# A change to a kernel

A Trainium2 kernel in raw Bass. Each change is traced through the code before it is run; then its result is given, and at the end why.

## The inputs

From the reference program:

~~~python
kernel_name = 'mk_lm_tower_d2_tok_ids768_r4_55d991'
~~~

The reference program's inputs, by name, type and shape:

~~~text
x: int32 [32, 128]
mask_BS_i1_0: int32 [32, 128]
L0_tok_tok_w: float32 [30522, 192]
L0_tok_pos_w: float32 [128, 192]
L0_tok_type_w: float32 [2, 192]
L0_tok_gamma: float32 [192]
L0_tok_beta: float32 [192]
L0_attn_Wq: float32 [192, 192]
L0_attn_Wk: float32 [192, 192]
L0_attn_Wv: float32 [192, 192]
L0_ffn_phi: float32 [64, 16, 192]
L0_ffn_ln_g: float32 [64, 192]
L0_ffn_ln_b: float32 [64, 192]
L0_ffn_w1: float32 [64, 192, 384]
L0_ffn_b1: float32 [64, 384]
L0_ffn_w2: float32 [64, 384, 192]
L0_ffn_b2: float32 [64, 192]
L1_attn_w_qkv: float32 [576, 192]
L1_attn_w_proj: float32 [192, 192]
L1_attn_b_proj: float32 [192]
L1_ffn_router_w: float32 [192, 8]
L1_ffn_w1: float32 [8, 192, 768]
L1_ffn_b1: float32 [8, 768]
L1_ffn_w2: float32 [8, 768, 192]
L1_ffn_b2: float32 [8, 192]
~~~

## The kernel

This version passes the check below. Parts that the changes do not touch are left out, as marked.

~~~python
from contextlib import ExitStack
import concourse.bass as bass
from concourse import mybir
import numpy as np
F32 = mybir.dt.float32
F32R = mybir.dt.float32r
I32 = mybir.dt.int32
ALU = mybir.AluOpType
ACT = mybir.ActivationFunctionType
AX_X = mybir.AxisListType.X
ds = bass.ds
P = 128
NB = 32
D = 192
DR = D - P
GB = 4
NG = NB // GB
NE0 = 64
SP_E = 16
NS = NE0 * SP_E
NC = NS // P
# ... lines 22 to 26 left out
CAP = P * NB // NE1
# ... lines 28 to 65 left out
def keep_busy(pe, T, out, n):
    for _ in range(n):
        pe.matmul(out, T["spare"][:, 0:P], T["spare"][:], start=True, stop=True)
# ... lines 69 to 101 left out
def tower_program(nc, ins, out):
    with ExitStack() as ctx:
        al = Alloc(nc, ctx)
        T = {}
        T["ident"] = al.sb("ident", [P, P])
        T["h_wide"] = al.sb("h_all_and_logits", [P, NB, D + NE1])
# ... lines 108 to 111 left out
        T["bank"] = ctx.enter_context(nc.psum_tensor("bank", [P, 8, 512], F32))
        T["xs"] = nc.dram_tensor("slot_sums", [NS, NB, 1 + D], F32, kind="Internal").ap()
        T["lg"] = nc.dram_tensor("slot_logits", [NB, P, NC, P], F32, kind="Internal").ap()
        T["nm_rows"] = nc.dram_tensor("token_neg_max_rows", [NB, P], F32, kind="Internal").ap()
        T["nm"] = al.sb("token_neg_max", [P, NB])
        T["ys"] = nc.dram_tensor("slot_outputs", [NS, NB, D], F32, kind="Internal").ap()
# ... lines 118 to 122 left out
        with ExitStack() as c1:
            small = ExpertLoads(Alloc(nc, c1), al, "e0", NE0, H0, T["xs"].rearrange("s b d -> (s b) d"),
                                ins["w1_0"], ins["b1_0"], ins["w2_0"], (ins["ln_g"], ins["ln_b"]))
            with ExitStack() as c2:
# ... lines 127 to 131 left out
                for n, shape in (("M", [P, 2, D]), ("Wv", [P, 2, D]),
                                 ("causal", [P, P]), ("pos0", [P, D]), ("dtype", [P, D]),
                                 ("maskf", [P, NB]), ("gamma", [P, D]), ("beta", [P, D]),
                                 ("phiT0", [P, NS]), ("phiT1", [P, NS])):
                    T[n] = a2.sb(n, shape)
                T["ids"] = a2.sb("ids", [P, NB], I32)
                T["phi_norm"] = a2.sb("phi_norm", [P, 2, SP_E])
                tower_sems = tower_phase(nc, ins, T, small)
            with ExitStack() as c3:
                early = CombineLoads(Alloc(nc, c3), al, T, ins)
                expert_phase(nc, T, "e0", small, T["ys"].rearrange("s b d -> (s b) d"), ins["b2_0"], ACT.Gelu, al,
                             then=early)
# ... lines 144 to 234 left out
        turn_blocks(pe, banks[0], banks[1], self.rows[u], ident, self.turned)
    def first_take(self, act, banks):
        act.wait_ge(self.small_in, 16 * 7)
        for k, c in enumerate((4 * P, 2 * P)):
            act.wait_ge(self.turned, k + 1)
            act.activation(self.xf[:, k, 0:c], banks[k][:, 0:c], ACT.Identity, bias=self.lnb[:, k, 0:1],
                           scale=self.lng[:, k, 0:1]).then_inc(self.x_taken, 1)
    def first_round(self, act):
        act.wait_ge(self.x_taken, 2)
        act.activation(self.xhi[0][:, 0, :], self.xf[:, 0, :], ACT.Copy)
        round_rest(act, self.xst[0], self.xf[:, 1, 0:2 * P]).then_inc(self.x_hi_ready, 1)
    def first_w1_hi(self, dve):
        dve.wait_ge(self.w1_in[0], 48)
        dve.tensor_copy(self.w1hi[0][:], self.w1raw[0][:]).then_inc(self.w1_hi_ready, 1)
    def first_w1_lo(self, dve):
        dve.wait_ge(self.w1_hi_ready, 1)
        dve.tensor_tensor(self.w1lo[0][:], self.w1raw[0][:], self.w1hi[0][:].bitcast(F32), ALU.subtract
                          ).then_inc(self.w1_split, 1)
    def first_split(self, dve):
        dve.wait_ge(self.x_hi_ready, 1)
        dve.tensor_tensor(self.xlo[0][:], self.xf[:, 0, :], self.xhi[0][:, 0, :].bitcast(F32), ALU.subtract)
        less_rounded(dve, self.xst[0], self.xf[:, 1, 0:2 * P]).then_inc(self.x_split, 1)
    def second_take(self, dve, banks):
        dve.wait_ge(self.small_in, 16 * 7)
        wait_apart(dve, self.x_split, 1)
        for k, c in enumerate((4 * P, 2 * P)):
            dve.wait_ge(self.turned, 2 + k + 1)
            dve.tensor_scalar(self.xf[:, k, 0:c], banks[k][:, 0:c], self.lng[:, k, 1:2], self.lnb[:, k, 1:2],
                              ALU.mult, ALU.add).then_inc(self.x_taken, 1)
    def load_first_weights(self, sp):
        self.load_small(sp)
        for u in range(2):
            self.load_w1(sp, u, u)
            self.load_w2(sp, u, u)
class CombineLoads:
    def __init__(self, sb_of, sem_of, T, ins):
        sb, sem = sb_of.sb, sem_of.sem
        self.T, self.ins = T, ins
        self.lg = [sb(f"slot_logits{u}", [P, NC, P]) for u in range(2)]
        self.nmb = [sb(f"token_neg_max_rows{u}", [P, P]) for u in range(2)]
        self.Wraw, self.R = sb("Wqkv", [P, 2, 3 * D]), sb("router", [P, 2, NE1])
        self.Whi, self.Wlo = [sb(f"Wqkv_and_router_{n}", [P, 2, 3 * D + NE1], F32R) for n in ("hi", "lo")]
        self.WpT, self.R_in, self.WpT_in = sb("WprojT_two_parts", [P, 2, 2 * P]), sem("router_in"), sem("WprojT_in")
        self.cos, self.sin = sb("rope_cos", [P, 2 * D]), sb("rope_sin", [P, 2 * D])
        self.rank, self.numbers = sb("rank", [P, NE1]), sb("token_numbers", [P, NB])
        self.cT = sb("combineT", [P, NC, P])
        self.W_in, self.tables_in, self.router_in = sem("qkv_weights_in"), sem("attn1_tables_in"), sem("rank_in")
        self.lg_in = [sem(f"slot_logits_in{u}") for u in range(2)]
        self.W_hi_ready, self.W_split = sem("W_hi_ready"), sem("W_split")
        self.C_ready, self.C_exp = sem("C_ready"), sem("C_exp")
        self.Wp = sb("Wproj_and_router_two_parts", [P, 2, D + NE1])
        self.slots = [sb(f"slot_outputs_then_w1_part{k}", [P, NC * (D + 1)]) for k in range(2)]
        self.ysb = [w[:].rearrange("p (c d) -> p c d", c=NC) for w in self.slots]
        self.ys_in, self.ones_set = [sem(f"slot_out_in{u}") for u in range(2)], sem("ones_set")
        self.ys_last_in = [sem(f"last_slots_out_in{u}") for u in range(2)]
    def load_logits(self, sp, b):
        sp.dma_start(self.lg[b % 2][:], self.T["lg"][b]).then_inc(self.lg_in[b % 2], 16)
        sp.dma_start(self.nmb[b % 2][:], self.T["nm_rows"][b, :].partition_broadcast(P)).then_inc(self.lg_in[b % 2], 16)
    def load_outputs(self, sp, b, chunks, done):
        ys = self.T["ys"][:, b, :].rearrange("(c p) d -> p c d", p=P)
        sp.dma_start(self.ysb[b % 2][:, chunks, 0:D], ys[:, chunks, :]).then_inc(done[b % 2], 16)
    def first_outputs(self, sp, stored):
        for u in range(2):
# ... lines 298 to 313 stand in the diff
        for k, rows in ((0, slice(0, P)), (1, slice(0, DR)), (1, slice(DR, P))):
            sp.dma_start(self.Wraw[rows, k, :], ins["Wqkv"][0:P] if k == 0 else ins["Wqkv"][P:D]).then_inc(self.W_in, 16)
        for u in range(3):
            sp.wait_ge(self.T["kept_stored"][u], 16 * ((NG * NC // 2 + 2 - u) // 3))
        sp.wait_ge(self.T["nm_stored"], 16)
        for b in range(2):
            self.load_logits(sp, b)
        self.first_outputs(sp, stored)
        sp.dma_start(self.cos[:], ins["cos"]).then_inc(self.tables_in, 16)
        sp.dma_start(self.sin[:], ins["sin"]).then_inc(self.tables_in, 16)
        sp.dma_start(self.Wp[:, :, 0:D], ins["Wproj"]).then_inc(self.tables_in, 16)
        sp.dma_start(self.WpT[:, 0, :], ins["WprojT"][0:P]).then_inc(self.WpT_in, 16)
        sp.dma_start(self.WpT[0:DR, 1, :], ins["WprojT"][P:D]).then_inc(self.WpT_in, 16)
        for c, rows, of in ((0, slice(0, P), slice(0, P)), (1, slice(0, DR), slice(P, D)), (1, slice(DR, P), slice(P, D))):
            sp.dma_start(self.R[rows, c, :], ins["router"][of]).then_inc(self.R_in, 16)
        sp.dma_start(self.rank[:], ins["rank"].partition_broadcast(P)).then_inc(self.router_in, 16)
        sp.dma_start(self.numbers[:], ins["numbers"]).then_inc(self.router_in, 16)
    def scalar(self, act):
        act.wait_ge(self.W_in, 48)
        act.activation(self.Whi[:, :, 0:3 * D], self.Wraw[:], ACT.Copy).then_inc(self.W_hi_ready, 1)
        act.wait_ge(self.C_ready, 1)
        act.activation(self.cT[:], self.lg[0][:], ACT.Exp).then_inc(self.C_exp, 1)
    def gpsimd(self, pool):
        for u in range(2):
            pool.memset(self.ysb[u][:, :, D:], 1.0).then_inc(self.ones_set, 1)
    def vector(self, dve):
        dve.wait_ge(self.lg_in[0], 32)
        dve.tensor_tensor(self.lg[0][:], self.lg[0][:], self.nmb[0][:].unsqueeze(1).broadcast_to([P, NC, P]), ALU.add
                          ).then_inc(self.C_ready, 1)
        dve.wait_ge(self.W_hi_ready, 1)
        dve.tensor_tensor(self.Wlo[:, :, 0:3 * D], self.Wraw[:], self.Whi[:, :, 0:3 * D].bitcast(F32), ALU.subtract
                          ).then_inc(self.W_split, 1)
def tower_phase(nc, ins, T, small):
    with ExitStack() as ctx:
        al = Alloc(nc, ctx)
        sb, sem = al.sb, lambda n: al.sem(f"tower_{n}")
        bank, ident, h, half = T["bank"], T["ident"], T["h"], T["half"]
        ids = T["ids"]
        maski, type0, type1 = sb("maski", [P, NB], I32), sb("type0", [P, D]), sb("type1", [P, D])
        WqT0, WqT1 = sb("WqT0", [P, D + DR]), sb("WqT1", [DR, D + DR])
        Mhi, Mlo = sb("M_hi", [P, 2, P], F32R), sb("M_lo", [P, 2, P], F32R)
        M_rest = sb("M_rest_hi_and_lo", [P, 2, 2 * DR], F32R)
        Wvhi, Wvlo = sb("Wv_hi", [P, 2, D], F32R), sb("Wv_lo", [P, 2, D], F32R)
        M_hi_ready, M_split, Wv_hi_ready, Wv_split = sem("M_hi_ready"), sem("M_split"), sem("Wv_hi_ready"), sem("Wv_split")
        WkT0, WkT1 = sb("WkT0", [P, D]), sb("WkT1", [DR, D])
        half16 = sb("minus_half16", [P, SP_E])
        q_repeated = sem("q_columns_repeated")
        ids_in, tables_in, qk_in, wv_in, phi_in = (sem(n) for n in (
            "ids_in", "tables_in", "qk_in", "wv_in", "phi_in"))
        gathered = [sem(f"rows_gathered{g}") for g in range(NG)]
        consts, zeroed, qk_product, M_ready = sem("pool_constants"), sem("zeroed"), sem("qk_product"), sem("M_ready")
        phi_squares, phi_powed = sem("phi_squares"), sem("phi_powed")
        phi_scaled, phi_hi_ready, phi_ready = sem("phi_scaled"), sem("phi_hi_ready"), sem("phi_ready")
        vector_steps = sem("vector_steps")
        typed, xn = sb("typed", [P, GB, D]), small.rows_wide[0]
        st6, mv = sb("ln_stats", [P, GB, 6]), sb("ln_mean_var", [P, GB, 2])
        ve, rs = sb("ln_var_eps", [P, GB]), sb("ln_rstd", [P, GB])
        evar, erstd, xn_ready = sem("emb_var_ready"), sem("emb_rstd_ready"), sem("xn_ready")
        xT_done, xT_took = sem("xT_product"), sem("xT_took")
        xT = small.xf
        xThi, xTlo = small.xhi[0], small.xlo[0]
        xTboth, xT_hi_ready, xT_split = small.xst[0], sem("xT_hi_ready"), sem("xT_split")
        qT0, qT1 = sb("qT0", [P, GB * P]), sb("qT1_two_parts", [P, GB * P])
# ... lines 377 to 392 left out
        stage = sb("slot_stage", [P, 3, GB, 1 + D])
# ... lines 394 to 396 left out
        stored = T["sums_stored"]
# ... lines 398 to 403 left out
        nm_rows = sb("token_max_rows", [NB, P])
# ... lines 405 to 412 left out
        def run_maxes(n):
            return n // NC * (NC - 1) + n % NC
        def kept_columns(n):
            return kept[:, n // 2 % 3, :, n % 2, :]
        def each_slot(slot):
            def group(g):
                return g if 0 <= g < NG else None
            def column(n):
                return n if 0 <= n < NG * NC else None
            for t in range(NG + 3):
                for s in range(NC):
                    n = (t - 3) * NC + s + 3
                    slot(t, s, group(t), group(t - 1), group(t - 2), column(n), column(n - 1), column(n - 2),
                         group(t - 4))
        with nc.Block() as block:
            @block.sync
            def _(sp):
# ... lines 430 to 447 left out
                def slot(t, s, e, a, x, n0, n1, n2, f):
                    if n0 is not None and n0 % 2:
                        g, c = divmod(n0 - 1, NC)
# ... lines 451 to 453 left out
                    if n2 is not None:
                        g, c = divmod(n2, NC)
                        sp.wait_ge(stage_ready, n2 + 1)
                        sp.dma_start(T["xs"][c * P:(c + 1) * P, g * GB:(g + 1) * GB, :],
                                     stage[:, n2 % 3, :, :]).then_inc(stored[n2 % 3], 16)
                    if t == LAST and s == 0:
                        for g in range(NG - 3, NG):
                            sp.wait_ge(stored[g * NC % 3], 16 * (g * NC // 3 + 1))
# ... lines 462 to 515 left out
            def _(dve):
# ... lines 517 to 600 left out
                def slot_input(x, s):
# ... lines 602 to 604 left out
                    if s == 1:
                        dve.wait_ge(xrstd, x + 1)
                        past(dve, sums_done, NC * (x - 2))
# ... lines 608 to 622 left out
                def running_max(n):
                    d, c = divmod(n, NC)
# ... lines 625 to 640 left out
                def phi_normed(k):
                    dve.wait_ge(phi_powed, k + 1)
                    phi = T[f"phiT{k}"][:].rearrange("d (n p) -> d n p", p=SP_E)
                    dve.tensor_tensor(phi, phi, T["phi_norm"][:, k:k + 1, :].broadcast_to([P, NE0, SP_E]),
# ... lines 645 to 711 left out
                dve.memset(zero[:, :, 1:2], float(NB * P)).then_inc(zeroed, 1)
# ... lines 713 to 719 left out
            def _(act):
# ... lines 721 to 740 left out
                def evict(e_before, e, a, x, s):
# ... lines 742 to 753 left out
                    if s == 3 and x is not None:
                        past(act, logits, NC * (x - 1))
                        take(x3T_done, 2 * x + 1, T["x_hi"][x % 2][:], b5, x_hi_took)
                    if s == 4 and x is not None:
                        past(act, logits, NC * (x - 1))
# ... lines 759 to 785 left out
                def take_sums(n):
                    act.wait_ge(sums_done, n + 1)
                    past(act, stored[n % 3], 16 * (n // 3))
                    act.activation(stage[:, n % 3, :, :].rearrange("p (k j) d -> p k j d", k=2), U,
# ... lines 790 to 816 left out
                act.activation(nm_rows[:], b5[0:NB, 0:P], ACT.Copy).then_inc(nm_rows_ready, 1)
            @block.tensor
            def _(pe):
                idle_bank = bank[:, 2, :]
                pe.wait_ge(T["spare_set"], 1)
                keep_busy(pe, T, idle_bank, 14)
# ... lines 823 to 827 left out
                keep_busy(pe, T, idle_bank, 48)
# ... lines 829 to 892 left out
                def turn_max(f):
                    pe.wait_ge(run_max_ready, (f + 1) * (NC - 1))
# ... lines 895 to 899 left out
                def logits_of(n):
                    d, c = divmod(n, NC)
# ... lines 902 to 919 left out
                def slot_sums(n):
                    pe.wait_ge(disp_ready, n + 1)
                    past(pe, stage_ready, n)
                    for j in range(GB):
                        last = pe.matmul(U[:, j // 2, j % 2, :], disp[:, n % 2, j * P:(j + 1) * P],
                                         x3[n // NC % 3][:, j, 0:1 + D], start=True, stop=True)
                    last.then_inc(sums_done, 1)
                def slot(t, s, e, a, x, n0, n1, n2, f):
                    if (a == 0 and s != 1) or (a == 1 and s in (0, 2, 4)):
                        keep_busy(pe, T, idle_bank, 6 if (s, a) in ((0, 0), (5, 0), (0, 1)) else 3)
# ... lines 930 to 961 left out
                pe.transpose(b5[0:NB, 0:P], T["nm"][:], ident[:]).then_inc(nm_turned, 1)
                keep_busy(pe, T, bank[:, 6, :], 6)
# ... lines 964 to 970 left out
def expert_phase(nc, T, name, L, dst, b2, act_fn, sem_of, routed_to=None, then=None):
# ... lines 972 to 975 left out
    with ExitStack() as ctx:
        sb = lambda n, *a: Alloc(nc, ctx).sb(f"{name}_{n}", *a)
        sem = lambda n: sem_of.sem(f"{name}_{n}")
        bank, ident = T["bank"], T["ident"]
# ... lines 980 to 992 left out
        stage = [sb(f"stage{u}", [P, 4, D]) for u in range(2)]
        ysum = [sb(f"ysum{u}", [P, 4, D]) for u in range(2)] if routed else stage
# ... lines 995 to 999 left out
        hf, loaded = sb("h_full", [P, MT, 512]), sb("table_loaded", [P, 1])
        rows_in, w1_in, w2_in, small_in = L.rows_in, L.w1_in, L.w2_in, L.small_in
        b2_in, stored = [sem(f"b2_in{u}") for u in range(2)], [sem(f"stored{u}") for u in range(2)]
        w1_hi_ready, w1_split = L.w1_hi_ready, L.w1_split
        act_steps = sem("act_steps")
        w1_done, w2_done = sem("w1_product"), sem("w2_product")
        acted, y_added = sem("acted"), sem("y_added")
        if routed:
            tags = [sb(f"tags{u}", [P, 4, TAG]) for u in range(2)]
            numbers = [sb(f"token_numbers{u}", [P, 4, 1], I32) for u in range(2)]
            tags_in, gated = [sem(f"tags_in{u}") for u in range(2)], sem("gated")
        def f32(ap):
            return ap.bitcast(F32)
        def hbank(u, m):
            return bank[:, 2 + (u * MT + m) % 2, :]
        def in_quarters(n):
            return routed and isinstance(n, int) and n == n_exp - 1
        def quarter(j):
            return bank[:, 4 + j, 0:D]
        def ybank(u):
            return bank[:, 4 + 2 * u:6 + 2 * u, 0:2 * D]
        def each_pair(eng, turn):
            turn(0)
            with eng.Fori(1, turns - 2) as i:
                turn(i)
            turn(turns - 2)
            turn(turns - 1)
        with nc.Block() as block:
            @block.sync
            def _(sp):
                def load_rows(n, u):
                    if ln is not None:
                        past(sp, normed, n - 1)
                        L.load_sums(sp, n, u)
                        return
                    past(sp, turned, 2 * (n - 1))
                    L.load_rows(sp, n, u)
                def load_w1(n, u):
                    past(sp, w1_split, n - 1)
                    L.load_w1(sp, n, u)
                def load_w2(n, u):
                    past(sp, w2_done, halves * (n - 1))
                    L.load_w2(sp, n, u)
                def turn(i):
                    for u in range(2):
                        n = i * 2 + u
                        if ln is not None and (not isinstance(n, int) or n + 4 < n_exp):
                            load_rows(n + 4, u)
                        if not isinstance(n, int) or n + 3 < n_exp:
                            load_w1(n + 3, 1 - u)
                        if ln is None and (not isinstance(n, int) or n + 4 < n_exp):
                            load_rows(n + 4, u)
                        if not isinstance(n, int) or n + 2 < n_exp:
                            load_w2(n + 2, u)
                if routed:
                    load_rows(2, 0)
                load_w1(2, 0)
                if routed:
                    load_rows(3, 1)
                if not routed:
                    for k in range(3):
                        sp.wait_ge(T["sums_stored"][k], 16 * ((NG * NC + 2 - k) // 3))
                    sp.wait_ge(T["xm_filled"], 16 * NE1 * CAP // (4 * P))
# ... lines 1063 to 1069 stand in the diff
            if ln is not None:
                @block.gpsimd
                def _(pool):
                    def turn(i):
                        for u in range(2):
                            n = i * 2 + u
                            pool.wait_ge(var_ready, n + 1)
                            past(pool, normed, n - 1)
                            pool.tensor_tensor(rs[u][:], ve[u][:], half[:], ALU.pow).then_inc(rstd_ready, 1)
                    with pool.Fori(1, turns - 1) as i:
                        turn(i)
                    turn(turns - 1)
                    then.gpsimd(pool)
            if routed:
                @block.gpsimd
                def _(pool):
                    def turn(i):
                        for u in range(2):
                            n = i * 2 + u
                            for j in range(4):
                                if in_quarters(n):
                                    wait_apart(pool, gated, 2 * n + j + 1)
                                elif j % 2 == 0:
                                    wait_apart(pool, gated, 2 * n + j // 2 + 1)
                                pool.indirect_dma_start(
                                    out=routed_to,
                                    out_offset=bass.IndirectOffsetOnAxis(ap=numbers[u][:, j, :], axis=0),
                                    in_=ysum[u][:, j, :], in_offset=None, bounds_check=NB * P - 1,
                                    oob_is_err=False, compute_op=ALU.add).then_inc(stored[u], 16)
                    each_pair(pool, turn)
            @block.tensor
            def _(pe):
                def turn_rows(n, u):
                    if ln is not None:
                        pe.wait_ge(normed, n + 1)
                    else:
                        pe.wait_ge(rows_in[u], 48 * (n // 2 + 1) if isinstance(n, int) else (n - u) * 24 + 48)
                    if routed:
                        past(pe, x_split, n)
                    else:
                        past(pe, x_taken, 2 * n)
                    turn_blocks(pe, bank[:, 0, :], bank[:, 1, :], rows[u], ident, turned)
                def turn(i):
                    for u in range(2):
                        n = i * 2 + u
                        begun = 2 if routed and isinstance(n, int) and n == 0 else 0
                        pe.wait_ge(w1_split, n + 1)
                        if begun:
                            pe.wait_ge(x_hi_ready, 1)
                            for m in range(begun):
                                ms = slice(m * P, (m + 1) * P)
                                pe.matmul(hbank(u, m), w1hi[u][:, 0, ms], xhi[u][:, 0, :], start=True, stop=False)
                                pe.matmul(hbank(u, m), w1lo[u][:, 0, ms], xhi[u][:, 0, :], start=False, stop=False)
                        pe.wait_ge(x_split, n + 1)
                        for m in range(begun):
                            ms = slice(m * P, (m + 1) * P)
                            pe.matmul(hbank(u, m), w1hi[u][:, 0, ms], xlo[u][:], start=False, stop=False)
                            pe.matmul(hbank(u, m), w1hi[u][:, 1, ms], xst[u][:], start=False, stop=False)
                            pe.matmul(hbank(u, m), w1lo[u][:, 1, ms], xst[u][:], start=False, stop=True
                                      ).then_inc(w1_done, 1)
                        if begun:
                            turn_rows(1, 1)
# ... lines 1132 to 1142 left out
                        past(pe, y_added, halves * (n if in_quarters(n) else n - 1))
# ... lines 1144 to 1154 left out
                if routed:
                    idle_bank = bank[:, 7, :]
                    keep_busy(pe, T, idle_bank, 7)
                    turn_rows(0, 0)
                    keep_busy(pe, T, idle_bank, 5)
                each_pair(pe, turn)
                if not routed:
                    keep_busy(pe, T, hbank(0, 0), 8)
            @block.scalar
            def _(act):
# ... lines 1165 to 1175 left out
                def round_turned(n, u):
                    act.wait_ge(turned, 2 * n + 1)
                    past(act, w1_done, (n - 1) * MT)
                    act.activation(xhi[u][:, 0, :], bank[:, 0, :], ACT.Copy).then_inc(x_hi_ready, 1)
                    act.wait_ge(turned, 2 * n + 2)
                    round_rest(act, xst[u], bank[:, 1, 0:2 * P]).then_inc(x_hi_ready, 1)
                def take_x(n, u):
                    if routed:
                        round_turned(n, u)
                        return
                    for k, c in enumerate((4 * P, 2 * P)):
                        act.wait_ge(turned, 2 * n + k + 1)
                        past(act, x_split, n)
                        act.activation(xf[:, k, 0:c], bank[:, k, 0:c], ACT.Identity, bias=lnb[:, k, ds(n, 1)],
                                       scale=lng[:, k, ds(n, 1)]).then_inc(x_taken, 1)
                    round_x(n, u)
                def round_x(n, u):
                    act.wait_ge(x_taken, 2 * n + 2)
                    past(act, w1_done, (n - 1) * MT)
                    act.activation(xhi[u][:, 0, :], xf[:, 0, :], ACT.Copy)
                    round_rest(act, xst[u], xf[:, 1, 0:2 * P]).then_inc(x_hi_ready, 1)
                def send(n, u):
                    if routed:
                        past(act, gated, 2 * (n - 1))
                        parts = 4 if in_quarters(n) else 2
                        for k in range(parts):
                            js = slice(k * 4 // parts, (k + 1) * 4 // parts)
                            act.wait_ge(y_added, 2 * n + k + 1)
                            act.activation(stage[u][:, js, :], ysum[u][:, js, :], act_fn).then_inc(act_steps, 1)
                    else:
                        act.wait_ge(y_added, n + 1)
                        act.dma_start(dst[ds(n * 512, 512), :].rearrange("(p j) d -> p j d", j=4),
                                      stage[u][:]).then_inc(stored[u], 16)
                def turn(i):
                    for u in range(2):
                        n = i * 2 + u
                        ahead = not routed and isinstance(n, int) and n == 0
                        if not ahead and (not isinstance(n, int) or (2 if routed else 1) <= n + 1 < n_exp):
                            w1_hi(n + 1, 1 - u, i + u)
                        if in_quarters(n):
                            load_tags(n, u)
                            send(n - 1, 1 - u)
                        for m in range(MT):
                            act.wait_ge(w1_done, n * MT + m + 1)
                            act.activation(hf[:, m, :], hbank(u, m), act_fn,
                                           bias=b1s[:, m, ds(n, 1)]).then_inc(acted, 1)
                            if routed and isinstance(n, int) and n == 0 and m == 1:
                                take_x(1, 1)
                            if m == (1 if routed else MT - 1) and not in_quarters(n) and (
                                    not isinstance(n, int) or n > 0):
                                send(n - 1, 1 - u)
                        if ahead:
                            round_x(1, 1)
                            w1_hi(1, 1, 0)
                        if routed and not in_quarters(n):
                            load_tags(n, u)
                        if not isinstance(n, int) or n + 1 < n_exp:
                            load_b2(n + 1, 1 - u)
                        if not isinstance(n, int) or n + 2 < n_exp:
                            take_x(n + 2, u)
                load_b2(0, 0)
                act.activation(loaded[:], T["half"][:, 0:1], act_fn)
                if routed:
                    act.wait_ge(small_in, 16)
                    take_x(0, 0)
# ... lines 1241 to 1246 stand in the diff
                def split_x(n, u):
                    if routed:
                        dve.wait_ge(x_hi_ready, 2 * n + 1)
                        dve.tensor_tensor(xlo[u][:], bank[:, 0, :], f32(xhi[u][:, 0, :]), ALU.subtract)
                        dve.wait_ge(x_hi_ready, 2 * n + 2)
                        less_rounded(dve, xst[u], bank[:, 1, 0:2 * P]).then_inc(x_split, 1)
                        return
                    dve.wait_ge(x_hi_ready, n + 1)
                    dve.tensor_tensor(xlo[u][:], xf[:, 0, :], f32(xhi[u][:, 0, :]), ALU.subtract)
                    less_rounded(dve, xst[u], xf[:, 1, 0:2 * P]).then_inc(x_split, 1)
                def w1_lo(n, u):
                    dve.wait_ge(w1_hi_ready, n + 1)
                    dve.tensor_tensor(w1lo[u][:], w1raw[u][:], f32(w1hi[u][:]), ALU.subtract).then_inc(w1_split, 1)
                def slot_stats(n, u):
                    wait_apart(dve, rows_in[u], 16 * (n // 2 + 1) if isinstance(n, int) else (n - u) * 8 + 16)
                    st = Steps(dve, ln_steps, n, 9)
                    s = weights_of(sums[u])
                    for j in range(4):
                        st.did(dve.bn_stats(st6[:, j, :], features_of(sums[u], j)))
                    st.did(dve.scalar_tensor_tensor(eps_s2[u][:].rearrange("p (i two) -> p i two", two=2), s, EPS, s,
                                                    ALU.mult, ALU.mult))
                    st.wait_apart()
                    for j in range(4):
                        st.did(dve.bn_aggr(mv[u][:, j, :], st6[:, j, :]))
                    st.wait()
                    dve.tensor_tensor(ve[u][:], mv[u][:, :, 1], eps_s2[u][:], ALU.add).then_inc(var_ready, 1)
                def slot_norm(n, u):
                    dve.wait_ge(rstd_ready, n + 1)
                    past(dve, turned, 2 * (n - 1))
                    for j in range(4):
                        last = dve.tensor_scalar(rows[u][:, j, :], features_of(sums[u], j), mv[u][:, j, 0:1],
                                                 rs[u][:, j:j + 1], ALU.subtract, ALU.mult)
                    last.then_inc(normed, 1)
                def turn(i):
                    for u in range(2):
                        n = i * 2 + u
                        if ln is not None and isinstance(n, int) and n == 0:
                            slot_stats(2, 0)
                            slot_norm(2, 0)
                        if not isinstance(n, int) or n + 1 < n_exp:
                            split_x(n + 1, 1 - u)
                        if not isinstance(n, int) or (2 if routed else 1) <= n + 1 < n_exp:
                            w1_lo(n + 1, 1 - u)
                        if ln is not None and (not isinstance(n, int) or n + 3 < n_exp):
                            slot_stats(n + 3, 1 - u)
                            slot_norm(n + 3, 1 - u)
                        if routed and (not isinstance(n, int) or n > 0):
                            gate(n - 1, 1 - u, i - 1 + u)
                        if then is not None and isinstance(n, int) and n == n_exp - 1:
                            then.vector(dve)
                        dve.wait_ge(b2_in[u], 16 * (i + 1))
                        past(dve, stored[u], (64 if routed else 16) * i)
                        y_out = ysum[u][:].rearrange("p (a c) d -> p a c d", a=2)
                        y_in = ybank(u).rearrange("p a (c d) -> p a c d", c=2)
                        if in_quarters(n):
                            dve.wait_ge(tags_in[u], 16 * (i + 1))
                            dve.tensor_copy(numbers[u][:], tags[u][:, :, 1:2])
                            for j in range(4):
                                dve.wait_ge(w2_done, 2 * n + j + 1)
                                dve.tensor_tensor(ysum[u][:, j, :], quarter(j), b2s[u][:], ALU.add
                                                  ).then_inc(y_added, 1)
                                dve.wait_ge(act_steps, 2 * n + j + 1)
                                dve.tensor_scalar(ysum[u][:, j, :], stage[u][:, j, :], tags[u][:, j, 0:1], None, ALU.mult
                                                  ).then_inc(gated, 1)
                            continue
                        for k in range(halves):
                            part = slice(k * (2 // halves), (k + 1) * (2 // halves))
                            dve.wait_ge(w2_done, halves * n + k + 1)
                            dve.tensor_tensor(y_out[:, part], y_in[:, part], b2s[u][:].unsqueeze(1).unsqueeze(1)
                                              .broadcast_to([P, 2 // halves, 2, D]), ALU.add).then_inc(y_added, 1)
                def gate(n, u, i):
                    dve.wait_ge(tags_in[u], 16 * (i + 1))
                    dve.tensor_copy(numbers[u][:], tags[u][:, :, 1:2])
                    for k in range(2):
                        js = slice(2 * k, 2 * k + 2)
                        dve.wait_ge(act_steps, 2 * n + k + 1)
                        dve.tensor_tensor(ysum[u][:, js, :], stage[u][:, js, :],
# ... lines 1324 to 1327 left out
def combine_phase(nc, ins, T, out, early, large, sem_of):
    with ExitStack() as ctx:
        al = Alloc(nc, ctx)
        sb, sem = al.sb, sem_of.sem
        bank, ident, h, half = T["bank"], T["ident"], T["h"], T["half"]
        lg, nmb, cT, Whi, Wlo = early.lg, early.nmb, early.cT, early.Whi, early.Wlo
        cos, sin, rank, numbers = early.cos, early.sin, early.rank, early.numbers
        ysb = early.ysb
# ... lines 1336 to 1381 left out
        NPAIR = NB // 2
        def combine_weights(b):
            return lg[1][:] if b == 1 else cT[:]
        def each_turn(turn):
            def batch(b):
                return b if 0 <= b < NB else None
# ... lines 1388 to 1390 left out
            for t in range(NB + 5):
                turn(t, t % 2, batch(t + 1), batch(t), batch(t - 1), batch(t - 2), batch(t - 3),
                     pair(4, t), pair(5, t), pair(6, t))
        with nc.Block() as block:
            @block.sync
            def _(sp):
# ... lines 1397 to 1401 left out
                def load_outputs(b):
                    past(sp, S["Y_done"], b - 1)
                    early.load_outputs(sp, b, slice(0, NC), ys_in)
                for u in range(2):
                    sp.wait_ge(early.stored[u], 16 * NE0 // 2)
                def turn(t, u, n, y, q, a, p, r, z, w):
                    if 2 <= t + 1 < NB:
                        load_outputs(t + 1)
                    if t + 2 < NB:
                        load_logits(t + 2)
                    if t == NB - 4:
                        large.load_first_weights(sp)
                    if 0 <= t - 4 < NB:
# ... lines 1415 to 1420 left out
                sp.wait_ge(out_stored, 16 * NB)
# ... lines 1422 to 1426 left out
                for u in range(2):
                    pool.memset(vs[u][:], 0.0).then_inc(S["values_padded"], 1)
                def scatter(w, j):
                    pool.indirect_dma_start(
                        out=T["xm"], out_offset=bass.IndirectOffsetOnAxis(ap=to_i[w % 3][:, j:j + 1], axis=0),
                        in_=x5[w % 3][:, j, :], in_offset=None, bounds_check=NE1 * CAP - 1,
                        oob_is_err=False).then_inc(scattered[w % 3], 16)
                def powers4(y):
                    pool.wait_ge(S["ln4_var"], y + 1)
                    pool.tensor_tensor(rs4[:], ve[:, 0:1], half[:, 0:1], ALU.pow).then_inc(S["ln4_rstd"], 1)
                    if y == 0:
                        pool.wait_ge(S["half_set"], 1)
                    past(pool, S["v_took"], y - 3)
                    pool.tensor_tensor(std4[:, y % 4:y % 4 + 1], ve[:, 0:1], plus_half[:], ALU.pow
                                       ).then_inc(S["ln4_std"], 1)
                def rsqrt5(p):
                    pool.wait_ge(S["ln5_var"], p + 1)
                    past(pool, S["router_exped"], p // 2 - 1)
                    pool.tensor_tensor(rs5[:, p % 4:p % 4 + 1], ve[:, 1:2], half[:, 0:1], ALU.pow
                                       ).then_inc(S["ln5_rstd"], 1)
                def turn(t, u, n, y, q, a, p, r, z, w):
                    if w is not None:
                        pool.wait_ge(S["placed"], w + 1)
                        pool.wait_ge(S["numbered"], w + 1)
                        scatter(w, 0)
                    if y is not None:
                        powers4(y)
                    if p is not None:
                        rsqrt5(p)
                    if w is not None:
                        scatter(w, 1)
                    if t == 1:
                        pool.memset(upto[:], 1.0).then_inc(S["pool_tables"], 1)
                        pool.wait_ge(S["pool_tables"], 1)
                        pool.affine_select(out=upto[:], in_=upto[:], compare_op=ALU.is_ge, fill=0.0, base=0,
                                           pattern=[[1, P]], channel_multiplier=-1).then_inc(S["pool_tables"], 1)
                    if z is not None:
                        if z == 0:
                            pool.wait_ge(router_in, 32)
                        past(pool, scattered[z % 3], 32 * (z // 3))
                        pool.tensor_copy(x5[z % 3][:, :, 1:2], numbers[:, 2 * z:2 * z + 2].unsqueeze(2)
                                         ).then_inc(S["numbered"], 1)
                each_turn(turn)
            @block.tensor
            def _(pe):
                def sum_router():
                    pe.wait_ge(early.R_in, 48)
                    pe.wait_ge(S["ones_table"], 1)
                    matmuls(pe, R_sums, [(ones[:], early.R[:, 0, :]), (ones[0:DR], early.R[0:DR, 1, :])]
                            ).then_inc(S["R_summed"], 1)
                def project_router():
                    pe.wait_ge(early.WpT_in, 32)
                    pe.wait_ge(S["R_centred"], 1)
                    for g in range(2):
                        gs = slice(g * P, (g + 1) * P)
                        last = matmuls(pe, WpR[:, g, :], [(early.WpT[:, 0, gs], Rc[:, 0, :]),
                                                          (early.WpT[0:DR, 1, gs], Rc[0:DR, 1, :])])
                    last.then_inc(S["WpR_done"], 1)
                def outputs_of(y, u):
                    pe.wait_ge(ys_in[u], 16 * (y // 2 + 1))
                    pe.wait_ge(S["C_exp"], y + 1)
                    past(pe, S["h2_ready"], y)
                    if y > 1:
# ... lines 1490 to 1496 stand in the diff
                    last.then_inc(S["Y_done"], 1)
                def heads_of(o, c, done):
                    matmuls(pe, o, [
                        (x4hi[:, 0:P], Whi[:, 0, c]), (x4hi[:, 0:P], Wlo[:, 0, c]), (x4lo[:], Whi[:, 0, c]),
                        (x4both[:], Whi[:, 1, c]), (x4both[:], Wlo[:, 1, c])]).then_inc(S[done], 1)
                def turn(t, u, n, y, q, a, p, r, z, w):
                    if t > NB:
                        keep_busy(pe, T, bank[:, 0, :], 2 if t == NB + 2 else 6)
                    if y is not None:
                        if y == 0:
                            keep_busy(pe, T, bank[:, 6, :], 2)
                            pe.wait_ge(S["ones_set"], 2)
                            outputs_of(0, 0)
                            sum_router()
                            outputs_of(1, 1)
                        elif y > 1:
                            outputs_of(y, u)
                    if q is not None:
                        if q == 0:
                            project_router()
                            pe.wait_ge(S["W_split"], 1)
                        pe.wait_ge(S["x4_split"], q + 1)
                        past(pe, S["qk_took"], q)
                        heads_of(bank[:, 2, 0:2 * D], slice(0, 2 * D), "qk_done")
                    if p is not None:
                        if p == 0:
                            pe.wait_ge(tables_in, 48)
                            pe.wait_ge(S["WpR_took"], 1)
                        pe.wait_ge(S["o_ready"], p + 1)
                        matmuls(pe, projected, [(oT[:, g * P:(g + 1) * P], Wp[:, g, :]) for g in range(2)]
                                ).then_inc(S["p_done"], 1)
                    if a is not None:
                        for k in range(3):
                            pe.wait_ge(S["S_exp"], 4 * a + 2 + k)
                            for m in range(4):
                                s, g = divmod(k * 4 + m, 3)
                                last = pe.transpose(bank[:, 4 + k, m * P:(m + 1) * P], pr[:, s, g, :], ident[:])
                            last.then_inc(S["pT_done"], 1)
                    if z is not None:
                        pe.wait_ge(S["S_exp"], 4 * (NB if a is None else a + 1))
                        past(pe, S["counts_read"], z)
                        if z == 0:
                            pe.wait_ge(S["pool_tables"], 2)
                        pe.wait_ge(S["chosen"], z + 1)
                        matmuls(pe, bank[:, 7, 0:P], [(upto[:], onehot_wide[:]), (ones[:], so_far_wide[:])]
                                ).then_inc(S["counted"], 1)
                    if q is not None:
                        if q == 0:
                            keep_busy(pe, T, bank[:, 4, :], 6)
                        pe.wait_ge(S["rope_ready"], q + 1)
                        for k in (0, 1):
                            if k == 1:
                                past(pe, S["h3_ready"], q - 1)
                            for g in range(3):
                                last = pe.transpose(
                                    bank[:, 2 - k, g * P:(g + 1) * P],
                                    qk[:, k * NH + 4 * g:k * NH + 4 * g + 4, :].rearrange("p a d -> p (a d)"),
                                    ident[:])
                        last.then_inc(S["qkT_done"], 1)
                    if q is not None:
                        past(pe, S["v_took"], q)
                        if q == 0:
                            pe.wait_ge(S["R_split"], 1)
# ... lines 1560 to 1566 left out
                    if a is not None:
                        past(pe, S["v_took"], min(a + 1, NB))
# ... lines 1569 to 1587 left out
                    if a is not None:
                        past(pe, S["qk_took"], min(t, NB))
# ... lines 1590 to 1592 left out
                        if t > NB:
                            keep_busy(pe, T, bank[:, 0, :], 3)
# ... lines 1595 to 1602 left out
                keep_busy(pe, T, bank[:, 0, :], 28)
            @block.scalar
            def _(act):
# ... lines 1606 to 1633 left out
                def turn(t, u, n, y, q, a, p, r, z, w):
# ... lines 1635 to 1643 left out
                    if z is not None and t != NB + 1:
# ... lines 1645 to 1665 left out
                    if a is not None:
                        past(act, S["v_done"], min(a + 2, NB))
# ... lines 1668 to 1670 left out
                    if z is not None and t == NB + 1:
                        exp_logits(z)
                    if t == NB + 1:
# ... lines 1674 to 1680 left out
            def _(dve):
                st = Steps(dve, steps)
                def less_max(b, chunks=slice(0, NC)):
# ... lines 1684 to 1687 left out
                    if chunks.stop == NC:
# ... lines 1689 to 1725 left out
                def turn(t, u, n, y, q, a, p, r, z, w):
# ... lines 1727 to 1764 left out
                    if n is not None and t >= 2:
                        less_max(n, slice(0, NC // 2))
# ... lines 1767 to 1846 left out
                    if n is not None and t >= 1:
                        less_max(n, slice(0 if t == 1 else NC // 2, NC))
# ... lines 1849 to 1865 left out
                    if t == NB + 4:
# ... lines 1867 to 1873 left out
def host_layout(inputs):
    a = {k: np.asarray(v) for k, v in inputs.items()}
    return {
# ... lines 1877 to 1884 left out
        "numbers": np.ascontiguousarray(np.arange(NB * P, dtype=np.float32).reshape(NB, P).T),
# ... lines 1886 to 1909 left out
def kernel(**inputs):
# ... lines 1911 to 1916 left out
    out = nc.dram_tensor("out", (NB, P, D), F32, kind="ExternalOutput").ap()
# ... lines 1918 to 1920 left out
~~~

## The check

Each version is built for the chip and then run in the instruction-level simulator with its race detector on. The run must end, and the outputs must be finite and agree with the reference within bounds. A version can fail by a data race, a semaphore race, a deadlock, NaN or inf, wrong values, a read of memory that it has not written, or a refusal by the build. The simulator fills memory that was never written with NaN and refuses most reads of bytes that still belong to an earlier tile.

## Change 1, to the kernel above

~~~diff
--- before.py
+++ after.py
@@ -298,16 +298,18 @@
             sp.wait_ge(stored[u], 16 * (NE0 - NE0 // NC) // 2)
         for b in range(2):
             self.load_outputs(sp, b, slice(0, NC - 1), self.ys_in)
-    def last_outputs(self, sp, stored, y_added, stage):
+    def last_outputs(self, sp, stored):
         own = P - P // (NE0 // NC)
         last = (NC - 1) * P
         for u in range(2):
             sp.wait_ge(stored[u], 16 * (NE0 // 2 - u))
         for b in range(2):
             sp.dma_start(self.ysb[b][0:own, NC - 1, 0:D], self.T["ys"][last:last + own, b, :]).then_inc(self.ys_last_in[b], 16)
-        sp.wait_ge(y_added, NE0)
+    def last_rows(self, act, y_added, stage):
+        own = P - P // (NE0 // NC)
+        act.wait_ge(y_added, NE0)
         for b in range(2):
-            sp.dma_start(self.ysb[b][own:P, NC - 1, 0:D], stage[0:P:NB // 4, b, :]).then_inc(self.ys_last_in[b], 16)
+            act.dma_start(self.ysb[b][own:P, NC - 1, 0:D], stage[0:P:NB // 4, b, :]).then_inc(self.ys_last_in[b], 16)
     def sync(self, sp, stored):
         ins = self.ins
         self.stored = stored
@@ -1063,7 +1065,7 @@
                 each_pair(sp, turn)
                 if then is not None:
                     then.sync(sp, stored)
-                    then.last_outputs(sp, stored, y_added, stage[1])
+                    then.last_outputs(sp, stored)
                 if routed:
                     for u in range(2):
                         sp.wait_ge(stored[u], 64 * turns)
@@ -1241,6 +1243,7 @@
                 each_pair(act, turn)
                 if then is not None:
                     then.scalar(act)
+                    then.last_rows(act, y_added, stage[1])
                 send(n_exp - 1, 1)
             @block.vector
             def _(dve):
@@ -1490,7 +1493,6 @@
                         pe.wait_ge(S["x4_split"], y)
                     for c in range(NC):
                         if y < 2 and c == NC - 1:
-                            keep_busy(pe, T, bank[:, 6, :], 6 if y == 0 else 0)
                             pe.wait_ge(early.ys_last_in[u], 32)
                         last = pe.matmul(bank[:, 0, 0:D + 1], combine_weights(y)[:, c, :], ysb[u][:, c, :],
                                          start=c == 0, stop=c == NC - 1)
~~~

### Trace

1. Hunks in order.
   - `last_outputs` loses `y_added, stage`, the wait `sp.wait_ge(y_added, NE0)` and two DMAs.
   - New `last_rows` has `act.wait_ge(y_added, NE0)` and the same two DMAs on ScalarE's queue, into `ysb[b][own:P, NC-1, 0:D]`, +16 on `ys_last_in[b]`.
   - The sync call drops two arguments.
   - The scalar block calls `last_rows` between `then.scalar(act)` and `send(n_exp - 1, 1)`.
   - `keep_busy` on PSUM bank 6 leaves `outputs_of`.

2. Indices. NE0=64, NS=1024, NC=8, so `own`=128-16=112 and `last`=896. SP writes partitions 0..111 of chunk 7; ScalarE's queue writes 112..127, slots 1008..1023, expert 63's 16 slots. Stage row p*4+j equals local_slot*32+batch, so for batch b<4 the row is at p=8*slot, j=b. `stage[0:P:NB // 4, b, :]` names partitions 0,8,..,120: 16 rows by 192, matching. Partitions stay in dim 0, and the same-dtype copy is legal for HWDGE. `act.dma_start` already appears in `send`. `y_added` and `stage` are in the enclosing scope.

3. Is `stage[1]` complete when read? In the unrouted phase `send` waits `y_added >= n+1`, one increment per expert. Expert 0 gives 1, expert 31 gives 32, expert 63 gives 64. The increment sits on the `tensor_tensor` whose `y_out` is `ysum[1]`, which is `stage[1]` because `ysum = ... else stage`. The wait for 64 covers it, and no later expert overwrites it. `send(63, 1)` also only reads `stage[1]`, so the reads do not conflict.

4. Can ScalarE block for ever? It finishes `each_pair`, issues W_hi, then waits C_ready. VectorE's turn 63 waits `lg_in[0] >= 32`, raises C_ready, waits W_hi_ready (already issued), and then adds expert 63. TensorE needs only `acted` values from ScalarE's finished loop for that product. ScalarE reaches 64 and issues the rows, then `send`. SP needs `stored[0] >= 512` and `stored[1] >= 496`; expert 61's store was issued by `send(61)` during turn 62, and expert 62's by `send(62)` during turn 63. Neither SP wait needs `send(63)`. No cycle appears.

5. Does the destination still belong to tower memory whose DMAs only SP waited for? SP waits `sums_stored`, `xm_filled`, `kept_stored` and `nm_stored` before `load_logits(0)`. That load raises `lg_in[0]`, VectorE waits 32 and raises C_ready, and ScalarE waits for C_ready before `last_rows`. The order is therefore transitive despite the change of queue.

6. Do other writes meet the moved one? GpSimd's memset writes only column D. SP's DMAs write chunks 0..6, or partitions 0..111 of chunk 7. The moved copy writes features 0..191 on partitions 112..127. All are disjoint, so no queue order is needed. The next full load of `ysb[0]`, batch 2, waits Y_done 1; that product follows TensorE's wait for the rows.

7. Can one queue satisfy the wait early? `ys_last_in[b]` gets exactly 16 from SP and 16 from ScalarE's queue. `pe.wait_ge(early.ys_last_in[u], 32)` needs all 32. The Trainium skill's page on DMA warns that intermediate counts with two DMAs in flight do not tell what landed; here the wait is the total, so either arrival order is safe. No intermediate threshold on this semaphore is printed.

8. What did the removed SP wait protect? SP now can finish its section of this phase before expert 63 is added, but its first printed waits in the combine phase are `early.stored[u] >= 512`. `stored[1]` at 512 includes the DMA issued after `y_added` 64. The source's lifetime past the phase was closed by no SP completion wait before either: the rows DMA was merely issued by SP. Combine allocations and their first writers are partly left out, so no printed writer reuses `stage[1]` before the rows land; this leaves some residual risk.

9. `keep_busy(bank 6)` removal: its `start=True, stop=True` matmuls wrote scratch while the open group was in bank 0. Bank 6 is later written again before use, and no increment was attached. With count 0 for y=1 nothing ran anyway. Bank 0 still receives start at c=0 and stop at c=7.

10. The riskiest new access is ScalarE's DMA into the overlaid `ysb` rows, closed by C_ready before issue and the total of 32 before the read. Unseen reuse of `stage[1]` is the remaining risk. The forecast is a pass.

Verdict before the run: it passes the check (chance of passing: 83 in 100).

### Result

The version passed the check.

## Why change 1 passed

A near version deadlocked:

~~~text
DeadlockException: Deadlock detected!
simulate(): machine quiescent with 6 timeline(s) still parked — deadlock:
  Core 0: ACT waits for DVE, DVE waits for ACT.
  The program has branches, so an instruction said to be still to come may never run.
  Core 0: ACT is stuck at I-5805 (DMACopy, kernel.py:312): e0_y_added (Sem216) is 63 and must be >= 64. DVE I-6065 (TensorTensor, kernel.py:1319) would add 1, but comes 2 instructions after I-6061, where DVE is stuck.
  Core 0: DVE is stuck at I-6061 (TensorTensor, kernel.py:346): W_hi_ready (Sem199) is 0 and must be >= 1. ACT I-5808 (Activation, kernel.py:335) would add 1, but comes 2 instructions after I-5805, where ACT is stuck.
[cut]
~~~

From that version to this one:

~~~diff
--- before.py
+++ after.py
@@ -1243,7 +1243,6 @@
                 each_pair(act, turn)
                 if then is not None:
+                    then.scalar(act)
                     then.last_rows(act, y_added, stage[1])
-                if then is not None:
-                    then.scalar(act)
                 send(n_exp - 1, 1)
             @block.vector
~~~

The moved wait `act.wait_ge(y_added, NE0)` could most easily have closed a cycle. On VectorE, in the last trip, `then.vector(dve)` comes before expert 63's addition, and it contains `dve.wait_ge(self.W_hi_ready, 1)`. Only ScalarE raises `W_hi_ready`, in `then.scalar(act)`.

The passing version calls `then.scalar(act)` first. ScalarE raises `W_hi_ready`, and VectorE raises `C_ready` once `lg_in[0]` is 32. VectorE then passes both waits and brings `y_added` to 64, so `last_rows` can go on.

The near version calls `last_rows` first. Its message shows ACT I-5805 with `e0_y_added` at 63, needing 64. DVE I-6061 has `W_hi_ready` at 0, needing 1. The missing increments are DVE I-6065 and ACT I-5808, each 2 instructions behind its engine's stuck one. The message names both pairs. The deciding rule comes from the code and the message: each engine's stream runs in order, so a wait must not stand ahead of an increment that its own producer needs.

The data side holds through the total: 16 from SP's queue plus 16 from ScalarE's queue meet `pe.wait_ge(early.ys_last_in[u], 32)`. The Trainium skill's DMA page says that only a full count shows that the data landed.

The trace in hindsight. The forecast was right. Step 4 decided it: it follows ScalarE through W_hi and C_ready, VectorE through both waits to expert 63's addition, and SP through 512 and 496. These numbers recount correctly: experts 1 to 61 on the odd side give 31 stores, or 496. Step 10 names the DMA into `ysb` as the riskiest access, while the near version's failure lies in the order step 4 checked. Tested and sound: 1 to 7, 9. Step 8 rests on left-out combine allocations and on an unprinted rule of what a block's end waits for. The pass settles its doubt about reuse of `stage[1]` in the simulator only; nothing is shown for a chip.

To carry over. When a wait moves to another engine's queue, list what the awaited producer itself still waits for, and check that the new host issues those increments before the moved wait.
